# A change to a kernel

A Trainium2 kernel in raw Bass. Each change is traced through the code before it is run; then its result is given, and at the end why.

## The inputs

From the reference program:

~~~python
kernel_name = 'mk_prb_d1_jaxref_r4_b26716'
_drawn_inputs = setup_inputs
def setup_inputs(seed: int=0):
    np.random.seed(seed)
    _w = jnp.asarray
    def _L0_attn_setup():
        import jax, jax.numpy as jnp
        import numpy as np
        import math
        D_MODEL = 512
        NUM_HEADS = 16
        HEAD_DIM = D_MODEL // NUM_HEADS
        key = jax.random.key(seed)
        k_x, k_wqkv, k_bqkv, k_wo, k_bo = jax.random.split(key, 5)
        B, S = (2, 512)
        scale = 1.0 / math.sqrt(D_MODEL)
        return {'x': jax.random.normal(k_x, (B, S, D_MODEL), dtype=jnp.float32), 'w_qkv': jax.random.normal(k_wqkv, (3 * D_MODEL, D_MODEL), dtype=jnp.float32) * scale, 'b_qkv': jax.random.normal(k_bqkv, (3 * D_MODEL,), dtype=jnp.float32) * 0.01, 'w_out': jax.random.normal(k_wo, (D_MODEL, D_MODEL), dtype=jnp.float32) * scale, 'b_out': jax.random.normal(k_bo, (D_MODEL,), dtype=jnp.float32) * 0.01}
    _L0_attn_in = _L0_attn_setup()
    def _L0_ffn_setup():
        import jax, jax.numpy as jnp
        import numpy as np
        HIDDEN = 512
        INTER = 1408
        B, S = (2, 512)
        def _ternary(key, shape):
            return jax.random.randint(key, shape, -1, 2).astype(jnp.float32)
        key = jax.random.key(seed)
        ks = jax.random.split(key, 7)
        x = jax.random.normal(ks[0], (B, S, HIDDEN), dtype=jnp.float32)
        gate_w = _ternary(ks[1], (INTER, HIDDEN))
        up_w = _ternary(ks[2], (INTER, HIDDEN))
        down_w = _ternary(ks[3], (HIDDEN, INTER))
        gate_s = jax.random.uniform(ks[4], (INTER,), minval=0.01, maxval=0.1, dtype=jnp.float32)
        up_s = jax.random.uniform(ks[5], (INTER,), minval=0.01, maxval=0.1, dtype=jnp.float32)
        down_s = jax.random.uniform(ks[6], (HIDDEN,), minval=0.01, maxval=0.1, dtype=jnp.float32)
        return {'x': x, 'gate_w': gate_w, 'up_w': up_w, 'down_w': down_w, 'gate_s': gate_s, 'up_s': up_s, 'down_s': down_s}
    _L0_ffn_in = _L0_ffn_setup()
    _d = {'L0_attn_x': _L0_attn_in['x'], 'L0_attn_w_qkv': _L0_attn_in['w_qkv'], 'L0_attn_b_qkv': _L0_attn_in['b_qkv'], 'L0_attn_w_out': _L0_attn_in['w_out'], 'L0_attn_b_out': _L0_attn_in['b_out'], 'L0_ffn_gate_w': _L0_ffn_in['gate_w'], 'L0_ffn_up_w': _L0_ffn_in['up_w'], 'L0_ffn_down_w': _L0_ffn_in['down_w'], 'L0_ffn_gate_s': _L0_ffn_in['gate_s'], 'L0_ffn_up_s': _L0_ffn_in['up_s'], 'L0_ffn_down_s': _L0_ffn_in['down_s']}
    _x0 = _d['L0_attn_x']
    _d['L0_attn_x'] = jax.random.normal(jax.random.fold_in(jax.random.key(seed), 1), (16, 512, 512), dtype=_x0.dtype)
    del _x0
    return _d
def setup_inputs(seed=0):
    import zlib
    import numpy as np
    out = dict(_drawn_inputs(seed))
    spreads = {}
    factors = {'L0_attn_b_qkv': 8.0, 'L0_attn_b_out': 8.0}
    for name, (base, spread) in spreads.items():
        noise = np.random.default_rng([zlib.crc32(name.encode()), seed]).standard_normal(out[name].shape)
        drawn = base * np.exp(spread * noise) if base else spread * noise
        out[name] = jnp.asarray(drawn.astype(out[name].dtype))
    for name, factor in factors.items():
        out[name] = (out[name] * factor).astype(out[name].dtype)
    return out
~~~

## The kernel

This version passes the check below. Parts that the changes do not touch are left out, as marked.

~~~python
from contextlib import ExitStack
import math
import concourse.bass as bass
from concourse import mybir
F32 = mybir.dt.float32
F16 = mybir.dt.float16
I32 = mybir.dt.int32
ALU = mybir.AluOpType
ACT = mybir.ActivationFunctionType
AX = mybir.AxisListType.X
ABSMAX = bass.bass_isa.ReduceOp.absmax
P = 128
B, S, D = 16, 512, 512
H, HD = 16, 32
FF = 1408
EPS = 1e-5
DC = D // P
TT = S // P
# ... lines 19 to 21 left out
HG = P // HD
KQ = 3 * HD
MROWS = 2
KS_ROWS = KQ + MROWS
MSCALE = 1024.0
BIGHALF = 32768.0
OW = 66
HSHIFT = 2.0 ** -7
PW = 1280
POFF = [0, 512, 1024, 896]
# ... lines 32 to 34 left out
ITEMS = [("v", 2), ("v", 3)]
for f in range(NT):
    if f in QK_BEFORE:
        ITEMS += [(kind, t) for t in QK_BEFORE[f] for kind in "qk"]
    ITEMS += [("g", f), ("u", f)]
STEPS = range(-1, H + 1)
PLACES = {-1: (4, 2, 2)} | {s: (2, 1, 1) for s in range(H - 1)}
def lay_out():
    parts = [(n, k) for n, (kind, _) in enumerate(ITEMS) for k in range(PARTS[kind])]
    placed, ends = {}, {}
    for step, counts in PLACES.items():
        for place, count in enumerate(counts):
            placed[step, place], parts = parts[:count], parts[count:]
            for n, k in placed[step, place]:
                if k == PARTS[ITEMS[n][0]] - 1:
                    ends.setdefault((step, place), []).append(n)
    assert not parts
    return placed, ends
PLACED, ENDS = lay_out()
def qk_count(kind, t):
    return 2 * t + (kind == "k") + 1
STACK_DMAS = 6
PER = dict(
    qk_ready=QK, v_ready=TT, max_scores_ready=3 * H, max_rows_ready=H, scores_ready=H, pv_ready=H,
    gate_ready=NT, up_ready=NT, down_ready=TT, proj_ready=TT, attn_turned=DC, x_turned=DC,
    qk_hi=QK, v_hi=TT, max_stored=H, exp_done=H, p_hi=H, o_lo_part=H, tanh_done=NT, h_hi=NT,
# ... lines 61 to 67 stand in the diff
    stacked3=16 * STACK_DMAS * DC, x_loaded=16, res_loaded=16 * TT,
    out_stored=16 * TT,
)
LN_SEMS = {"ln_stats", "ln_moments", "ln_vareps", "ln_norm", "ln_hi", "ln_lo", "ln_rstd", "x_loaded",
           "x_turned", "x_t_done"}
QKV, GATE, UP, OUT, DOWN = range(5)
WIDTHS = [E3, FF, FF, D, D]
CHUNKS = [DC, DC, DC, DC, NT]
WB = 512
BLOCKS = [c * w // WB for c, w in zip(CHUNKS, WIDTHS)]
FIRST_BLOCK = [sum(BLOCKS[:i]) for i in range(5)]
GROUP, LAG = 2, 4
GROUPS = [[(FIRST_BLOCK[i] + j, min(GROUP, BLOCKS[i] - j)) for j in range(0, BLOCKS[i], GROUP)]
          for i in range(5)]
MAX_COL = {QKV: 0, "hidden": 1, GATE: 2, UP: 3, OUT: 4, DOWN: 5, "bias": 6}
def groups_until(i):
    return sum(len(g) for g in GROUPS[:i + 1])
def at(b, name, n):
    return b * PER[name] + n
def block_program(nc, x, w_qkv_t, b_qkv, w_out_t, b_out, gate_t, up_t, down_t, gate_s, up_s, down_s, out):
    with ExitStack() as ctx:
        def sb(name, shape, dt=F32):
            return ctx.enter_context(nc.sbuf_tensor(name, shape, dt))
        x_t = sb("x_t", [P, DC, 2, S], F16)
        n_stack, n_v, n_p, n_h, n_o = H * S, TT * H * OW, 8 * PW, 2 * NT * S, 2 * TT * D
        n_weights = 2 * WB * sum(BLOCKS)
        memory = sb("memory", [P, n_weights + 2 * n_stack + n_v + n_p + n_h + n_o], F16)
        stage = sb("stage", [P, 2, 2, 2, S], F16)
        hidden_tmp = sb("hidden_tmp", [P, 2, S])
        bout_bc = sb("bout_bc", [P, D])
        downs_bc = sb("downs_bc", [P, D])
        bv_bc = sb("bv_bc", [P, D])
        ident = sb("ident", [P, P], F16)
        big_ident = sb("big_ident", [P, P], F16)
        future = sb("future", [P, P], F16)
        bqk = sb("bqk", [P, QK])
        gs = sb("gs", [P, NT])
        us = sb("us", [P, NT])
        tanh_scale = sb("tanh_scale", [P, NT])
        h_scale = sb("h_scale", [P, NT])
        amax = sb("amax", [P, 8])
        part_max = sb("part_max", [P, 4])
        amax_all = sb("amax_all", [P, 8])
        two = sb("two", [P, 8])
        inv = sb("inv", [P, 8])
        cst = sb("cst", [P, 8])
        lo_block = sb("lo_block", [P, BLOCKS[GATE] + BLOCKS[UP]])
        lo_max = sb("lo_max", [P, 2])
        lo_flag = sb("lo_flag", [P, 2])
        stats = sb("stats", [P, TT, 6])
        moments = sb("moments", [P, TT, 2])
# ... lines 119 to 131 stand in the diff
        o_vv = o_qs + n_stack
        o_p = o_vv + n_v
        o_oh = o_p + n_p
        def area(offset, n):
            return memory[:, offset:offset + n]
        ks = area(o_ks, n_stack).rearrange("p (s n) -> p s n", s=H)
        qs = area(o_qs, n_stack).rearrange("p (s n) -> p s n", s=H)
        vv = area(o_vv, n_v).rearrange("p (k h w) -> p k h w", k=TT, h=H)
        p32 = [area(o_p + 2 * PW * i, 2 * PW).bitcast(F32) for i in range(2)]
        p32_blocks = [area(o_p + 2 * PW * i, 2 * 3 * 512).bitcast(F32)
                      .rearrange("p (a n) -> p a n", a=3)[:, :, 0:P] for i in range(2)]
        ph = [area(o_p + 4 * PW + PW * i, PW) for i in range(2)]
        pl = [area(o_p + 6 * PW + PW * i, PW) for i in range(2)]
        h_all = area(o_ht, n_h).rearrange("p (i w n) -> p i w n", i=NT, w=2)
        o_hl = area(o_oh, n_o).rearrange("p (w t n) -> p w t n", w=2, t=TT)
        o_t = area(o_qs, 2 * DC * S).rearrange("p (c w n) -> p c w n", c=DC, w=2)
        ffn_out = area(o_qs + 2 * DC * S, 2 * TT * D).bitcast(F32).rearrange("p (t n) -> p t n", t=TT)
        res = area(o_vv, 2 * TT * D).bitcast(F32).rearrange("p (t n) -> p t n", t=TT)
        x_in = area(o_p, 2 * TT * D).bitcast(F32).rearrange("p (t n) -> p t n", t=TT)
        x_hl = area(o_p + 2 * TT * D, 2 * TT * D).rearrange("p (w t n) -> p w t n", w=2, t=TT)
        def h_t(w, f, toks=slice(0, S)):
            return h_all[:, NT - 1 - f, w, toks]
# ... lines 154 to 157 left out
        def weight(i, w, chunk, cols):
            at_col = chunk * WIDTHS[i] + cols.start
            block, col = FIRST_BLOCK[i] + at_col // WB, at_col % WB
            n = cols.stop - cols.start
# ... lines 162 to 164 left out
        sem = {n: ctx.enter_context(nc.semaphore(n)) for n in PER}
# ... lines 166 to 193 left out
        def _(sp):
# ... lines 195 to 209 left out
            def row(b, last):
                for t in range(DC):
                    for j in range(HG):
# ... lines 213 to 215 left out
                        for side, dst in enumerate([qs, ks]):
# ... lines 217 to 219 left out
                            for g in range(3):
                                part = [(0, 0, 1), (0, 1, 0)][side][g]
                                sp.dma_start(dst[g * HD:(g + 1) * HD, t * HG + j, :],
                                             stage[j * HD:(j + 1) * HD, t % 2, side, part, :])\
                                  .then_inc(sem[name], 16)
                sp.wait_ge(sem["pv_ready"], at(b, "pv_ready", H))
                if not last:
                    sp.dma_start(x_in, x[b + 1].rearrange("(t p) n -> p t n", p=P)).then_inc(sem["x_loaded"], 16)
                for t in range(TT):
                    sp.dma_start(res[:, t, :], x[b].rearrange("(t p) n -> p t n", p=P)[:, t, :])\
                      .then_inc(sem["res_loaded"], 16)
                for t in range(TT):
                    sp.wait_ge(sem["out_added"], at(b, "out_added", t + 1))
                    sp.dma_start(out[b].rearrange("(t p) n -> p t n", p=P)[:, t, :], res[:, t, :])\
# ... lines 234 to 240 left out
        def _(pe):
            def mm(o, l, r, start, stop):
                return nc.tensor.matmul(o, lhsT=l, rhs=r, start=start, stop=stop, skip_group_check=True)
            def turn_x(b):
# ... lines 245 to 247 left out
                for c in range(DC):
                    for w in range(2):
                        for t in range(TT):
                            last = nc.tensor.transpose(
                                ps[:, 4 + c, :].bitcast(F16)[:, w * S + t * P:w * S + (t + 1) * P],
# ... lines 253 to 266 left out
            def row(b, first, last_row):
                def qk_part(bank, kind, t, k):
                    a, v = [(0, 0), (1, 0), (0, 1)][k]
                    col = (t + (DC if kind == "k" else 0)) * P
                    for c in range(DC):
                        last = mm(ps[:, bank, :], weight(QKV, a, c, slice(col, col + P)), x_t[:, c, v, :],
# ... lines 273 to 275 left out
                def v_part(bank, t, k):
                    a, v = [(0, 0), (1, 0), (0, 1)][k]
                    for c in range(DC):
                        last = mm(ps[:, bank, :], x_t[:, c, v, t * P:(t + 1) * P], weight(QKV, a, c, slice(2 * D, E3)),
# ... lines 280 to 282 left out
                def ffn_part(bank, i, f, k, name):
                    cols = slice(f * P, (f + 1) * P)
                    for c in range(DC):
                        last = mm(ps[:, bank, :], weight(i, 0, c, cols), x_t[:, c, k, :], k == 0 and c == 0,
# ... lines 287 to 289 left out
                    else:
                        with pe.If(has_lo["gate, up"] != 0):
                            for c in range(DC):
                                mm(ps[:, bank, :], weight(i, 1, c, cols), x_t[:, c, 0, :], False, False)
                def bank_read(n):
                    if n < 2:
                        return
                    kind, i = ITEMS[n - 2]
                    if kind == "v":
                        pe.wait_ge(sem["v_biased"], at(b, "v_biased", i + 1))
                    elif kind == "g":
                        pe.wait_ge(sem["gated"], at(b, "gated", i + 1))
                    elif kind == "u":
# ... lines 303 to 305 left out
                def fill(step, place):
                    for n, k in PLACED.get((step, place), []):
                        kind, i = ITEMS[n]
                        bank = 6 + n % 2
                        if first and k == 0 and (kind, i) == ("g", 0):
                            ffn_weights_ready()
                        if k == 0:
                            bank_read(n)
                        if kind == "v":
                            v_part(bank, i, k)
                        elif kind in "qk":
                            qk_part(bank, kind, i, k)
                        elif kind == "g":
                            ffn_part(bank, GATE, i, k, "gate_ready")
                        else:
                            ffn_part(bank, UP, i, k, "up_ready")
                pe.wait_ge(sem["x_t_done"], at(b, "x_t_done", DC))
                if first:
# ... lines 324 to 330 stand in the diff
                    for k in range(3):
                        v_part(4 + t, t, k)
                def scores_for_max(s, val):
                    name = f"stacked{s % HG}"
# ... lines 335 to 341 stand in the diff
                    for n, (qts) in enumerate([(3,), (0, 2), (1,)]):
                        if n == 2 and val >= 0:
                            values(val)
                        if n == 2 and s > 0:
                            pe.wait_ge(sem["exp_done"], at(b, "exp_done", s))
                        for qt in qts:
                            bank, col = AOFF[qt]
                            w = (qt + 1) * P
                            mm(ps[:, bank, col:col + w], qs[0:KQ, s, qt * P:(qt + 1) * P],
                               ks[0:KQ, s, 0:w], True, False)
                            last = mm(ps[:, bank, col + w - P:col + w], big_ident[:, :], future[:, :], False, True)
                        last.then_inc(sem["max_scores_ready"], 1)
                def max_rows(s):
                    pe.wait_ge(sem["max_lo"], at(b, "max_lo", s + 1))
                    for qt in range(TT):
                        last = mm(ps[0:MROWS, 3, qt * P:(qt + 1) * P], max_hl[:, qt, :], ident[:, :], True, True)
                    last.then_inc(sem["max_rows_ready"], 1)
                def scores(s):
                    pe.wait_ge(sem["max_stored"], at(b, "max_stored", s + 1))
                    for kt in (0, 1, 3, 2):
                        w = S - kt * P
                        last = mm(ps_flat[:, POFF[kt]:POFF[kt] + w], ks[0:KS_ROWS, s, kt * P:(kt + 1) * P],
                                  qs[0:KS_ROWS, s, kt * P:S], True, True)
                    last.then_inc(sem["scores_ready"], 1)
                def values(s):
                    if s == 0:
# ... lines 368 to 374 stand in the diff
                            cols = slice(POFF[kt] + (qt - kt) * P, POFF[kt] + (qt - kt + 1) * P)
                            mm(ps[:, 5, qt * OW:(qt + 1) * OW], ph[s % 2][:, cols], vv[:, kt, s, :], kt == 0, False)
                            last = mm(ps[:, 5, qt * OW:qt * OW + HD + 2], pl[s % 2][:, cols],
                                      vv[:, kt, s, 0:HD + 2], False, kt == qt)
                    last.then_inc(sem["pv_ready"], 1)
                for step in STEPS[:-2]:
                    nxt, val = step + 1, step - 1
                    scores_for_max(nxt, val)
                    fill(step, 0)
                    max_rows(nxt)
                    fill(step, 1)
                    scores(nxt)
                    fill(step, 2)
                def down(t):
                    if t == 0:
                        pe.wait_ge(sem["h_lo"], at(b, "h_lo", NT - 1))
                        pe.wait_ge(sem["exp_done"], at(b, "exp_done", H))
                        pe.wait_ge(sem["max_stored"], at(b, "max_stored", H))
                    toks = slice(t * P, (t + 1) * P)
                    groups = [range(NT - 1), range(NT - 1, NT)] if t == 0 else [range(NT)]
                    for tiles in groups:
                        if NT - 1 in tiles:
                            pe.wait_ge(sem["h_lo"], at(b, "h_lo", NT))
                        for i in tiles:
                            mm(ps[:, t, :], h_t(0, i, toks), weight(DOWN, 0, i, slice(0, D)), i == 0, False)
                        with pe.If(has_lo["down"] != 0):
                            for i in tiles:
                                mm(ps[:, t, :], h_t(0, i, toks), weight(DOWN, 1, i, slice(0, D)), False, False)
                        for i in tiles:
                            last = mm(ps[:, t, :], h_t(1, i, toks), weight(DOWN, 0, i, slice(0, D)), False, i == NT - 1)
                    last.then_inc(sem["down_ready"], 1)
                def turn_attention():
                    pe.wait_ge(sem["o_lo"], at(b, "o_lo", H))
                    pe.wait_ge(sem["hidden"], at(b, "hidden", NT))
                    for c in range(DC):
                        for w in range(2):
                            for t in range(TT):
                                last = nc.tensor.transpose(
                                    ps[:, 4 + c, :].bitcast(F16)[:, w * S + t * P:w * S + (t + 1) * P],
                                    o_hl[:, w, t, c * P:(c + 1) * P], ident[:, :])
                        last.then_inc(sem["attn_turned"], 1)
                def project(t):
                    pe.wait_ge(sem["ffn_scaled"], at(b, "ffn_scaled", t + 1))
                    if t == 0:
                        pe.wait_ge(sem["attn_t_done"], at(b, "attn_t_done", DC))
                    toks = slice(t * P, (t + 1) * P)
                    for k, (a, v) in enumerate([(0, 0), (1, 0), (0, 1)]):
                        for c in range(DC):
                            last = mm(ps[:, t, :], o_t[:, c, v, toks], weight(OUT, a, c, slice(0, D)),
                                      k == 0 and c == 0, k == 2 and c == DC - 1)
                    last.then_inc(sem["proj_ready"], 1)
                values(H - 2)
# ... lines 427 to 429 left out
                values(H - 1)
# ... lines 431 to 445 left out
        def _(act):
            def ln_hi(b):
                for t in range(TT):
                    act.wait_ge(sem["ln_norm"], at(b, "ln_norm", t + 1))
                    nc.scalar.copy(x_hl[:, 0, t, :], x_in[:, t, :]).then_inc(sem["ln_hi"], 1)
# ... lines 451 to 462 left out
            def keep_x(b, first):
                if not first:
                    act.wait_ge(sem["up_ready"], at(b - 1, "up_ready", NT))
                for c in range(DC):
                    act.wait_ge(sem["x_turned"], at(b, "x_turned", c + 1))
                    nc.scalar.copy(x_t[:, c, :, :].rearrange("p w n -> p (w n)"),
                                   ps[:, 4 + c, :].bitcast(F16)).then_inc(sem["x_t_done"], 1)
            keep_x(0, True)
            act.wait_ge(qkv_scaled, N_QKV_SCALED)
            def row(b, first, last_row):
                def qk_hi(bank, kind, t):
# ... lines 474 to 478 left out
                    nc.scalar.activation(stage[:, t % 2, int(kind == "k"), 0, :], ps[:, bank, :], ACT.Identity,
                                         bias=bqk[:, tile:tile + 1]).then_inc(sem["qk_hi"], 1)
                def v_hi(t):
# ... lines 482 to 484 left out
                    nc.scalar.copy(vv[:, t, :, 0:HD], hidden_tmp[:, t % 2, :].rearrange("p (h d) -> p h d", h=H))\
                        .then_inc(sem["v_hi"], 1)
                def tanh(bank, f):
# ... lines 488 to 490 left out
                    else:
                        act.wait_ge(sem["h_lo"], at(b, "h_lo", f - 1))
                    nc.scalar.activation(hidden_tmp[:, f % 2, :], ps[:, bank, :], ACT.Tanh,
                                         scale=tanh_scale[:, f:f + 1]).then_inc(sem["tanh_done"], 1)
                def h_hi(f):
                    act.wait_ge(sem["hidden"], at(b, "hidden", f + 1))
                    nc.scalar.copy(h_t(0, f), hidden_tmp[:, f % 2, :]).then_inc(sem["h_hi"], 1)
                def first_read(step, place):
                    for n in ENDS.get((step, place), []):
                        kind, i = ITEMS[n]
                        if kind in "qk":
                            qk_hi(6 + n % 2, kind, i)
                        elif kind == "g":
                            tanh(6 + n % 2, i)
                def second_read(step, place):
                    for n in ENDS.get((step, place), []):
                        kind, i = ITEMS[n]
                        if kind == "v":
# ... lines 509 to 514 stand in the diff
                v_hi(1)
                for step in STEPS:
                    nxt, val = step + 1, step - 1
                    first_read(step - 1, 2)
                    if 0 <= step < H:
                        act.wait_ge(sem["masked"], at(b, "masked", step + 1))
                        if step >= 2:
                            act.wait_ge(sem["pv_ready"], at(b, "pv_ready", step - 1))
                        nc.scalar.copy(ph[step % 2], p32[step % 2]).then_inc(sem["p_hi"], 1)
                    if 0 <= val:
                        act.wait_ge(sem["pv_ready"], at(b, "pv_ready", val + 1))
                        if val:
                            act.wait_ge(sem["o_sum"], at(b, "o_sum", val))
                        nc.scalar.copy(o_lo_sb[:, :, :], ps[:, 5, 0:TT * OW].rearrange(
                            "p (t w) -> p t w", t=TT)[:, :, HD + 2:OW]).then_inc(sem["o_lo_part"], 1)
                    if first and step in SPLIT_AT_START:
                        act.wait_ge(ffn_in_scaled, N_FFN_IN_SCALED)
                        split_hi(*SPLIT_AT_START[step])
                    if nxt < H:
                        act.wait_ge(sem["max_rows_ready"], at(b, "max_rows_ready", nxt + 1))
# ... lines 535 to 540 stand in the diff
                        if nxt >= 2:
                            act.wait_ge(sem["p_lo"], at(b, "p_lo", nxt - 1))
                        nc.scalar.activation(p32[nxt % 2], ps_flat[:, 0:PW], ACT.Exp,
                                             scale=cst[:, 0:1]).then_inc(sem["exp_done"], 1)
                    second_read(step, 0)
                    second_read(step, 1)
                    if first and step in SPLIT_AT_END:
                        split_hi(*SPLIT_AT_END[step])
                    if first and step + 1 in OUTS_SPLIT:
                        act.wait_ge(outs_scaled, 3)
                        split_hi(*OUTS_SPLIT[step + 1])
                for c in range(DC):
                    act.wait_ge(sem["attn_turned"], at(b, "attn_turned", c + 1))
                    if c == 0:
                        act.wait_ge(sem["scores_ready"], at(b, "scores_ready", H))
                    nc.scalar.copy(o_t[:, c, :, :].rearrange("p w n -> p (w n)"),
                                   ps[:, 4 + c, :].bitcast(F16)).then_inc(sem["attn_t_done"], 1)
# ... lines 558 to 565 left out
        def _(dve):
# ... lines 567 to 578 left out
            def power_of_two(cols, count, done):
                v.tensor_scalar(amax_all[:, cols], amax_all[:, cols], 2.0 ** -60, None, ALU.max).then_inc(scaling, 1)
                dve.wait_ge(scaling, count + 1)
                v.tensor_scalar(two[:, cols].bitcast(I32), amax_all[:, cols].bitcast(I32), 0x7F800000, None,
                                ALU.bitwise_and).then_inc(scaling, 1)
                dve.wait_ge(scaling, count + 2)
                v.reciprocal(inv[:, cols], two[:, cols]).then_inc(done, 3)
                dve.wait_ge(done, 3)
            def split_lo(i, groups):
                for n in groups:
                    dve.wait_ge(w_hi_done, groups_until(i - 1) + n + 1)
                    block, count = GROUPS[i][n]
                    v.scalar_tensor_tensor(out=part_of(1, block, count),
                                           in0=float32_of(block, count).rearrange("p (j n) -> p j n", n=WB),
                                           scalar=inv[:, MAX_COL[i]:MAX_COL[i] + 1], in1=part_of(0, block, count),
                                           op0=ALU.mult, op1=ALU.subtract).then_inc(w_lo_done, 1)
# ... lines 595 to 600 left out
            def prepare_qkv():
                dve.wait_ge(smalls_loaded, 16 * 6)
                hid, bias = MAX_COL["hidden"], MAX_COL["bias"]
                v.tensor_tensor(h_scale[:, :], gs[:, :], us[:, :], ALU.mult).then_inc(max_found, 1)
# ... lines 605 to 617 left out
                power_of_two(slice(0, 2), 0, qkv_scaled)
                split_lo(QKV, range(len(GROUPS[QKV])))
                v.tensor_scalar(bqk[:, :], bqk[:, :], inv[:, 0:1], None, ALU.mult).then_inc(qkv_scaled, 1)
                v.tensor_scalar(bv_bc[:, :], bv_bc[:, :], inv[:, 0:1], None, ALU.mult).then_inc(qkv_scaled, 1)
                v.tensor_scalar(h_scale[:, :], h_scale[:, :], inv[:, hid:hid + 1], HSHIFT, ALU.mult, ALU.mult)\
                    .then_inc(qkv_scaled, 1)
                v.tensor_scalar(cst[:, 0:1], two[:, 0:1], two[:, 0:1], 1.0 / math.sqrt(HD), ALU.mult, ALU.mult)\
# ... lines 625 to 627 left out
            def scale_ffn_in():
                dve.wait_ge(max_reduced, 2)
                power_of_two(slice(2, 4), 2, ffn_in_scaled)
                v.tensor_scalar(tanh_scale[:, :], gs[:, :], two[:, 2:3], 0.5, ALU.mult, ALU.mult)\
                    .then_inc(ffn_in_scaled, 1)
            def scale_outs():
                dve.wait_ge(max_reduced, 3)
                power_of_two(slice(4, 6), 4, outs_scaled)
                v.tensor_tensor(cst[:, 1:2], two[:, 0:1], two[:, 4:5], ALU.mult).then_inc(outs_scaled, 1)
                v.tensor_scalar(cst[:, 2:3], two[:, 1:2], two[:, 2:3], 0.5 / HSHIFT, ALU.mult, ALU.mult)\
                    .then_inc(outs_scaled, 1)
                dve.wait_ge(outs_scaled, 5)
                v.tensor_scalar(cst[:, 2:3], cst[:, 2:3], two[:, 3:4], two[:, 5:6], ALU.mult, ALU.mult)\
                    .then_inc(outs_scaled, 1)
                dve.wait_ge(outs_scaled, 6)
            def layernorm(b):
# ... lines 644 to 650 left out
                v.tensor_scalar(vareps[:, :], moments[:, :, 1], EPS, None, ALU.add).then_inc(sem["ln_vareps"], 1)
            def normalise(b):
                dve.wait_ge(sem["ln_rstd"], at(b, "ln_rstd", 1))
                for t in range(TT):
                    v.tensor_scalar(x_in[:, t, :], x_in[:, t, :], moments[:, t, 0:1], rstd[:, t:t + 1],
                                    ALU.subtract, ALU.mult).then_inc(sem["ln_norm"], 1)
                for t in range(TT):
                    dve.wait_ge(sem["ln_norm"], at(b, "ln_norm", t + 1))
                    dve.wait_ge(sem["ln_hi"], at(b, "ln_hi", t + 1))
                    v.tensor_tensor(x_hl[:, 1, t, :], x_in[:, t, :], x_hl[:, 0, t, :], ALU.subtract)\
# ... lines 661 to 664 left out
            def row(b, first, last_row):
                def qk_lo(bank, kind, t):
# ... lines 667 to 669 left out
                    v.scalar_tensor_tensor(out=stage[:, t % 2, int(kind == "k"), 1, :], in0=ps[:, bank, :],
                                           scalar=bqk[:, tile:tile + 1],
                                           in1=stage[:, t % 2, int(kind == "k"), 0, :],
                                           op0=ALU.add, op1=ALU.subtract).then_inc(sem["qk_lo"], 1)
                def v_bias(bank, t):
                    dve.wait_ge(sem["v_ready"], at(b, "v_ready", t + 1))
                    if t >= 2:
                        dve.wait_ge(sem["v_lo"], at(b, "v_lo", t - 1))
                    v.tensor_tensor(hidden_tmp[:, t % 2, :], ps[:, bank, :], bv_bc[:, :], ALU.add)\
                        .then_inc(sem["v_biased"], 1)
                def v_lo(t):
                    dve.wait_ge(sem["v_hi"], at(b, "v_hi", t + 1))
                    v.tensor_tensor(vv[:, t, :, HD + 2:OW],
                                    hidden_tmp[:, t % 2, :].rearrange("p (h d) -> p h d", h=H),
                                    vv[:, t, :, 0:HD], ALU.subtract).then_inc(sem["v_lo"], 1)
                def gated(bank, f):
                    dve.wait_ge(sem["tanh_done"], at(b, "tanh_done", f + 1))
                    v.scalar_tensor_tensor(out=hidden_tmp[:, f % 2, :], in0=hidden_tmp[:, f % 2, :], scalar=1.0,
                                           in1=ps[:, bank, :], op0=ALU.add, op1=ALU.mult).then_inc(sem["gated"], 1)
                def hidden(bank, f):
                    dve.wait_ge(sem["gated"], at(b, "gated", f + 1))
                    dve.wait_ge(sem["up_ready"], at(b, "up_ready", f + 1))
# ... lines 692 to 701 stand in the diff
                        bank = 6 + n % 2
                        if kind == "v":
                            v_bias(bank, i)
                        elif kind in "qk":
                            qk_lo(bank, kind, i)
                        elif kind == "g":
                            gated(bank, i)
                        else:
                            hidden(bank, i)
                def second_read(step, place):
                    for n in ENDS.get((step, place), []):
# ... lines 713 to 751 stand in the diff
                qk_lo(1, "k", 0)
                if first:
                    reduce_max(UP, 1, 3)
                for t in range(2):
                    v_bias(4 + t, t)
                for t in range(2):
                    v_lo(t)
                if first:
                    reduce_max(UP, 2, 3)
                for step in STEPS[:-2]:
                    nxt, val = step + 1, step - 1
                    row_max(nxt)
                    if first and step in SPLIT_AT_START:
                        if step == -1:
                            scale_ffn_in()
                        split_lo(*SPLIT_AT_START[step])
                    if first and step == FFN_FLAG_STEP:
                        dve.wait_ge(w_lo_done, groups_until(UP))
                        find_lo(0, FIRST_BLOCK[GATE], BLOCKS[GATE] + BLOCKS[UP], 0)
                    first_read(step - 1, 2)
                    second_read(step - 1, 0)
                    second_read(step - 1, 1)
                    if 0 <= val:
# ... lines 775 to 780 stand in the diff
                    if first and step in DOWN_MAX_STEPS:
                        reduce_max(DOWN, DOWN_MAX_STEPS.index(step), len(DOWN_MAX_STEPS))
                    if first and step == DOWN_MAX_STEPS[-1]:
                        scale_outs()
                    if first and step in SPLIT_AT_END:
                        split_lo(*SPLIT_AT_END[step])
                    if first and step in OUTS_SPLIT:
                        split_lo(*OUTS_SPLIT[step])
                    if first and step == max(OUTS_SPLIT) + 1:
                        dve.wait_ge(w_lo_done, groups_until(DOWN))
                        find_lo(1, FIRST_BLOCK[DOWN], BLOCKS[DOWN], 2)
                first_read(H - 2, 2)
                second_read(H - 2, 0)
# ... lines 794 to 807 stand in the diff
                        normalise(b + 1)
                    dve.wait_ge(sem["down_ready"], at(b, "down_ready", t + 1))
                    if t == 0:
                        dve.wait_ge(sem["scores_ready"], at(b, "scores_ready", H))
                    v.scalar_tensor_tensor(out=ffn_out[:, t, :], in0=ps[:, t, :], scalar=cst[:, 2:3],
                                           in1=downs_bc[:, :], op0=ALU.mult, op1=ALU.mult)\
                        .then_inc(sem["ffn_scaled"], 1)
                    if t == 0:
                        attention_out(H - 1)
# ... lines 817 to 824 stand in the diff
                row(b, False, False)
            row(B - 1, False, True)
        @block.gpsimd
        def _(pool):
            g = nc.gpsimd
            g.memset(ident[:, :], 0.0).then_inc(consts_done, 1)
            g.memset(big_ident[:, :], 0.0).then_inc(consts_done, 1)
            g.memset(future[:, :], 0.0).then_inc(consts_done, 1)
            g.memset(minus_half[:, :], -0.5).then_inc(consts_done, 1)
            pool.wait_ge(consts_done, 4)
            g.affine_select(out=ident[:, :], in_=ident[:, :], compare_op=ALU.not_equal, fill=1.0, base=0,
                            pattern=[[-1, P]], channel_multiplier=1).then_inc(consts_done, 1)
            g.affine_select(out=big_ident[:, :], in_=big_ident[:, :], compare_op=ALU.not_equal, fill=BIGHALF,
                            base=0, pattern=[[-1, P]], channel_multiplier=1).then_inc(consts_done, 1)
            g.affine_select(out=future[:, :], in_=future[:, :], compare_op=ALU.is_ge, fill=-BIGHALF,
                            base=0, pattern=[[-1, P]], channel_multiplier=1).then_inc(consts_done, 1)
            def all_max(cols, count):
                pool.wait_ge(batch_ready, count)
                g.partition_all_reduce(amax_all[:, cols], amax[:, cols], P, ABSMAX).then_inc(max_reduced, 1)
# ... lines 844 to 846 left out
                g.partition_all_reduce(lo_flag[:, col:col + 1], lo_max[:, col:col + 1], P, ABSMAX)\
                    .then_inc(flags_done, 1)
                pool.wait_ge(flags_done, col + 1)
            def rstd_of(b):
                pool.wait_ge(sem["ln_vareps"], at(b, "ln_vareps", 1))
                g.tensor_tensor(rstd[:, :], vareps[:, :], minus_half[:, :], ALU.pow).then_inc(sem["ln_rstd"], 1)
            rstd_of(0)
            pool.wait_ge(consts_done, N_CONSTS - 1)
            pool.wait_ge(sem["ln_rstd"], 1)
            g.memset(ks[KQ:KS_ROWS, :, :], MSCALE).then_inc(consts_done, 1)
            pool.wait_ge(consts_done, N_CONSTS)
            all_max(slice(0, 2), 1)
            def row(b, first, last_row):
                if not (isinstance(b, int) and b == 0):
                    pool.wait_ge(sem["out_stored"], at(b - 1, "out_stored", 16 * TT))
                edge = vv[:, :, :, HD:HD + 2].rearrange("p k h w -> p (k h) w")
# ... lines 863 to 868 stand in the diff
                        pool.wait_ge(sem["pv_ready"], at(b, "pv_ready", s - 1))
                    g.tensor_tensor(pl[s % 2], p32[s % 2], ph[s % 2], ALU.subtract).then_inc(sem["p_lo"], 1)
                for s in range(H + 1):
                    if first and s == 0:
                        pool.wait_ge(sem["ones_set"], 1)
# ... lines 874 to 879 stand in the diff
                        all_lo(0, 2)
                    if first and s == DOWN_MAX_STEPS[-1] + 1:
                        all_max(slice(4, 6), 5)
                    if first and s == max(OUTS_SPLIT) + 2:
                        all_lo(1, 4)
                    if s < H:
                        pool.wait_ge(sem["exp_done"], at(b, "exp_done", s + 1)).then_inc(wait_over["pool"], 1)
                        blocks = p32_blocks[s % 2]
                        g.affine_select(out=blocks, in_=blocks, compare_op=ALU.is_ge, fill=0.0, base=0,
                                        pattern=[[0, 3], [1, P]], channel_multiplier=-1)
                        part = p32[s % 2][:, POFF[3]:POFF[3] + P]
                        g.affine_select(out=part, in_=part, compare_op=ALU.is_ge, fill=0.0, base=0,
                                        pattern=[[1, P]], channel_multiplier=-1).then_inc(sem["masked"], 1)
                if not last_row:
                    rstd_of(b + 1)
                for t in range(TT):
# ... lines 896 to 901 stand in the diff
            row(B - 1, False, True)
def kernel(L0_attn_x, L0_attn_w_qkv, L0_attn_b_qkv, L0_attn_w_out, L0_attn_b_out, L0_ffn_gate_w, L0_ffn_up_w,
           L0_ffn_down_w, L0_ffn_gate_s, L0_ffn_up_s, L0_ffn_down_s):
    import numpy as np
    import concourse.bacc as bacc
    from concourse.bass_utils import run_bass_kernel_spmd
    nc = bacc.Bacc("TRN2", target_bir_lowering=False, num_devices=1, dynamic_dma_scratch_size=2048)
    arrays = {
        "x": L0_attn_x, "w_qkv_t": np.asarray(L0_attn_w_qkv).T, "b_qkv": L0_attn_b_qkv,
        "w_out_t": np.asarray(L0_attn_w_out).T, "b_out": L0_attn_b_out,
        "gate_t": np.asarray(L0_ffn_gate_w).T, "up_t": np.asarray(L0_ffn_up_w).T,
        "down_t": np.asarray(L0_ffn_down_w).T,
        "gate_s": L0_ffn_gate_s, "up_s": L0_ffn_up_s, "down_s": L0_ffn_down_s,
    }
    arrays = {k: np.ascontiguousarray(a) for k, a in arrays.items()}
    args = {k: nc.dram_tensor(k, a.shape, F32, kind="ExternalInput").ap() for k, a in arrays.items()}
# ... lines 918 to 921 left out
~~~

## The check

Each version is built for the chip and then run in the instruction-level simulator with its race detector on. The run must end, and the outputs must be finite and agree with the reference within bounds. A version can fail by a data race, a semaphore race, a deadlock, NaN or inf, wrong values, a read of memory that it has not written, or a refusal by the build. The simulator fills memory that was never written with NaN and refuses most reads of bytes that still belong to an earlier tile.

## Change 1, to the kernel above

~~~diff
--- before.py
+++ after.py
@@ -61,7 +61,7 @@
     attn_t_done=DC, x_t_done=DC,
     qk_lo=QK, v_biased=TT, v_lo=TT, block_max=4 * H, max_hi=H, max_lo=H, gated=NT, hidden=NT, h_lo=NT,
     o_recip=H, o_sum=H, o_norm=H, o_hi=H, o_lo=H,
-    ffn_scaled=TT, both_added=TT, out_added=TT,
+    ffn_scaled=TT, x_plus_ffn=TT, out_added=TT,
     ln_stats=TT, ln_moments=TT, ln_vareps=1, ln_norm=TT, ln_hi=TT, ln_lo=TT, ln_rstd=1,
     masked=H, p_lo=H, ones_set=1, x_plus_bias=TT,
     stacked0=16 * STACK_DMAS * DC, stacked1=16 * STACK_DMAS * DC, stacked2=16 * STACK_DMAS * DC,
@@ -119,13 +119,12 @@
         vareps = sb("vareps", [P, TT])
         minus_half = sb("minus_half", [P, TT])
         rstd = sb("rstd", [P, TT])
-        minus_max = sb("minus_max", [P, TT])
         max_hl = sb("max_hl", [P, TT, 2], F16)
         o_lo_sb = sb("o_lo_sb", [P, TT, HD])
-        o_tmp = sb("o_tmp", [P, TT, HD])
         l_recip = sb("l_recip", [P, TT])
         ps = ctx.enter_context(nc.psum_tensor("ps", [P, 8, 512], F32))
         ps_flat = ps[:, :, :].rearrange("p b n -> p (b n)")
+        minus_max = ps[:, 3, 0:TT]
         o_ht = n_weights
         o_ks = o_ht + n_h
         o_qs = o_ks + n_stack
@@ -324,7 +323,7 @@
                     pe.wait_ge(consts_done, N_CONSTS)
                 for n, kind in enumerate("qk"):
                     if not first:
-                        pe.wait_ge(sem["both_added"], at(b - 1, "both_added", n + 1))
+                        pe.wait_ge(sem["out_added"], at(b - 1, "out_added", n + 1))
                     for k in range(3):
                         qk_part(n, kind, 0, k)
                 for t in range(2):
@@ -335,7 +334,7 @@
                     pe.wait_ge(sem[name], at(b, name, 16 * STACK_DMAS * (s // HG + 1)))
                     if s == 0:
                         if not first:
-                            pe.wait_ge(sem["both_added"], at(b - 1, "both_added", 4))
+                            pe.wait_ge(sem["out_added"], at(b - 1, "out_added", 4))
                         pe.wait_ge(sem["v_biased"], at(b, "v_biased", 1))
                     else:
                         pe.wait_ge(sem["max_stored"], at(b, "max_stored", s))
@@ -368,7 +367,7 @@
                         pe.wait_ge(sem["v_lo"], at(b, "v_lo", TT))
                         pe.wait_ge(sem["ones_set"], at(b, "ones_set", 1))
                     else:
-                        pe.wait_ge(sem["o_sum"], at(b, "o_sum", s))
+                        pe.wait_ge(sem["o_lo"], at(b, "o_lo", s))
                     pe.wait_ge(sem["p_lo"], at(b, "p_lo", s + 1))
                     for qt in range(TT):
                         for kt in range(qt + 1):
@@ -509,6 +508,10 @@
                             v_hi(i)
                         elif kind == "u":
                             h_hi(i)
+                def o_hi(h):
+                    act.wait_ge(sem["o_norm"], at(b, "o_norm", h + 1))
+                    nc.scalar.copy(o_hl[:, 0, :, h * HD:(h + 1) * HD], ps[:, 5, 0:TT * OW].rearrange(
+                        "p (t w) -> p t w", t=TT)[:, :, 0:HD]).then_inc(sem["o_hi"], 1)
                 qk_hi(0, "q", 0)
                 qk_hi(1, "k", 0)
                 v_hi(0)
@@ -535,6 +538,8 @@
                         nc.scalar.copy(qs[KQ:KS_ROWS, nxt, :], ps[0:MROWS, 3, :]).then_inc(sem["max_stored"], 1)
                     first_read(step, 0)
                     second_read(step - 1, 2)
+                    if 0 <= val:
+                        o_hi(val)
                     first_read(step, 1)
                     if nxt < H:
                         act.wait_ge(sem["scores_ready"], at(b, "scores_ready", nxt + 1))
@@ -692,10 +697,6 @@
                     v.scalar_tensor_tensor(out=hidden_tmp[:, f % 2, :], in0=hidden_tmp[:, f % 2, :],
                                            scalar=h_scale[:, f:f + 1], in1=ps[:, bank, :], op0=ALU.mult,
                                            op1=ALU.mult).then_inc(sem["hidden"], 1)
-                def h_lo(f):
-                    dve.wait_ge(sem["h_hi"], at(b, "h_hi", f + 1))
-                    v.tensor_tensor(h_t(1, f), hidden_tmp[:, f % 2, :], h_t(0, f), ALU.subtract)\
-                        .then_inc(sem["h_lo"], 1)
                 def first_read(step, place):
                     for n in ENDS.get((step, place), []):
                         kind, i = ITEMS[n]
@@ -713,39 +714,38 @@
                         kind, i = ITEMS[n]
                         if kind == "v":
                             v_lo(i)
-                        elif kind == "u":
-                            h_lo(i)
                 def row_max(s):
                     for n, qts in enumerate([(3,), (0, 2), (1,)]):
                         dve.wait_ge(sem["max_scores_ready"], at(b, "max_scores_ready", 3 * s + n + 1))
                         for qt in qts:
                             bank, col = AOFF[qt]
+                            if n == 1:
+                                dve.wait_ge(sem["block_max"], at(b, "block_max", 4 * s + 1))
                             v.tensor_reduce(minus_max[:, qt:qt + 1], ps[:, bank, col:col + (qt + 1) * P], AX,
                                             ALU.max, negate=True).then_inc(sem["block_max"], 1)
                     dve.wait_ge(sem["block_max"], at(b, "block_max", 4 * s + 4))
-                    v.tensor_scalar(max_hl[:, :, 0], minus_max[:, :], 1.0 / MSCALE, None, ALU.mult)\
+                    v.tensor_scalar(max_hl[:, :, 0], minus_max, 1.0 / MSCALE, None, ALU.mult)\
                         .then_inc(sem["max_hi"], 1)
                     dve.wait_ge(sem["max_hi"], at(b, "max_hi", s + 1))
-                    v.scalar_tensor_tensor(out=max_hl[:, :, 1], in0=minus_max[:, :], scalar=1.0 / MSCALE,
+                    v.scalar_tensor_tensor(out=max_hl[:, :, 1], in0=minus_max, scalar=1.0 / MSCALE,
                                            in1=max_hl[:, :, 0], op0=ALU.mult, op1=ALU.subtract)\
                         .then_inc(sem["max_lo"], 1)
                 def attention_out(h):
                     o_ps = ps[:, 5, 0:TT * OW].rearrange("p (t w) -> p t w", t=TT)
-                    cols = slice(h * HD, (h + 1) * HD)
                     dve.wait_ge(sem["o_lo_part"], at(b, "o_lo_part", h + 1))
                     v.reciprocal(l_recip[:, :], o_ps[:, :, HD]).then_inc(sem["o_recip"], 1)
-                    v.tensor_tensor(o_tmp[:, :, :], o_ps[:, :, 0:HD], o_lo_sb[:, :, :], ALU.add)\
+                    v.tensor_tensor(o_ps[:, :, 0:HD], o_ps[:, :, 0:HD], o_lo_sb[:, :, :], ALU.add)\
                         .then_inc(sem["o_sum"], 1)
                     dve.wait_ge(sem["o_sum"], at(b, "o_sum", h + 1))
-                    v.tensor_tensor(o_tmp[:, :, :], o_tmp[:, :, :],
+                    v.tensor_tensor(o_ps[:, :, 0:HD], o_ps[:, :, 0:HD],
                                     l_recip[:, :].unsqueeze(2).to_broadcast([P, TT, HD]), ALU.mult)\
                         .then_inc(sem["o_norm"], 1)
-                    dve.wait_ge(sem["o_norm"], at(b, "o_norm", h + 1))
-                    v.tensor_copy(o_hl[:, 0, :, cols], o_tmp[:, :, :]).then_inc(sem["o_hi"], 1)
+                def attention_out_lo(h):
+                    o_ps = ps[:, 5, 0:TT * OW].rearrange("p (t w) -> p t w", t=TT)
+                    cols = slice(h * HD, (h + 1) * HD)
                     dve.wait_ge(sem["o_hi"], at(b, "o_hi", h + 1))
-                    v.tensor_tensor(o_hl[:, 1, :, cols], o_tmp[:, :, :], o_hl[:, 0, :, cols], ALU.subtract)\
+                    v.tensor_tensor(o_hl[:, 1, :, cols], o_ps[:, :, 0:HD], o_hl[:, 0, :, cols], ALU.subtract)\
                         .then_inc(sem["o_lo"], 1)
-                    dve.wait_ge(sem["o_lo"], at(b, "o_lo", h + 1))
                 qk_lo(0, "q", 0)
                 if first:
                     reduce_max(UP, 0, 3)
@@ -775,6 +775,8 @@
                         attention_out(val)
                     first_read(step, 0)
                     second_read(step - 1, 2)
+                    if 0 <= val:
+                        attention_out_lo(val)
                     first_read(step, 1)
                     if first and step == OUT_MAX_STEP:
                         reduce_max(OUT, 0, 1)
@@ -794,14 +796,12 @@
                 second_read(H - 2, 1)
                 second_read(H - 2, 2)
                 attention_out(H - 2)
+                attention_out_lo(H - 2)
                 def combine(t):
                     dve.wait_ge(sem["proj_ready"], at(b, "proj_ready", t + 1))
-                    v.scalar_tensor_tensor(out=ffn_out[:, t, :], in0=ps[:, t, :], scalar=cst[:, 1:2],
-                                           in1=ffn_out[:, t, :], op0=ALU.mult, op1=ALU.add)\
-                        .then_inc(sem["both_added"], 1)
-                    dve.wait_ge(sem["both_added"], at(b, "both_added", t + 1))
-                    dve.wait_ge(sem["x_plus_bias"], at(b, "x_plus_bias", t + 1))
-                    v.tensor_tensor(res[:, t, :], res[:, t, :], ffn_out[:, t, :], ALU.add)\
+                    dve.wait_ge(sem["x_plus_ffn"], at(b, "x_plus_ffn", t + 1))
+                    v.scalar_tensor_tensor(out=res[:, t, :], in0=ps[:, t, :], scalar=cst[:, 1:2],
+                                           in1=res[:, t, :], op0=ALU.mult, op1=ALU.add)\
                         .then_inc(sem["out_added"], 1)
                 for t in range(TT):
                     if t == 3 and not last_row:
@@ -817,8 +817,6 @@
                     if t == 2 and not last_row:
                         layernorm(b + 1)
                 for t in range(TT):
-                    if t == 0:
-                        dve.wait_ge(sem["ffn_scaled"], at(b, "ffn_scaled", TT))
                     combine(t)
             row(0, True, False)
             with dve.Fori(1, B - 1) as b:
@@ -863,6 +861,10 @@
                 pool.wait_ge(sem["x_t_done"], at(b, "x_t_done", DC)).then_inc(wait_over["pool"], 1)
                 g.memset(edge[:, :, 1:2], 0.0)
                 g.memset(edge[:, :, 0:1], 1.0).then_inc(sem["ones_set"], 1)
+                def h_lo(f):
+                    pool.wait_ge(sem["h_hi"], at(b, "h_hi", f + 1))
+                    g.tensor_tensor(h_t(1, f), hidden_tmp[:, f % 2, :], h_t(0, f), ALU.subtract)\
+                        .then_inc(sem["h_lo"], 1)
                 def p_lo(s):
                     pool.wait_ge(sem["p_hi"], at(b, "p_hi", s + 1))
                     if s >= 2:
@@ -874,6 +876,10 @@
                         all_max(slice(2, 4), 3)
                     if s >= 1:
                         p_lo(s - 1)
+                    for place in range(3):
+                        for n in ENDS.get((s - 2, place), []):
+                            if ITEMS[n][0] == "u":
+                                h_lo(ITEMS[n][1])
                     if first and s in (FFN_FLAG_STEP + 1, DOWN_MAX_STEPS[-1] + 1, max(OUTS_SPLIT) + 2):
                         pool.wait_ge(sem["p_lo"], s)
                     if first and s == FFN_FLAG_STEP + 1:
@@ -896,6 +902,11 @@
                     pool.wait_ge(sem["res_loaded"], at(b, "res_loaded", 16 * TT))
                     g.tensor_tensor(res[:, t, :], res[:, t, :], bout_bc[:, :], ALU.add)\
                         .then_inc(sem["x_plus_bias"], 1)
+                for t in range(TT):
+                    pool.wait_ge(sem["x_plus_bias"], at(b, "x_plus_bias", t + 1))
+                    pool.wait_ge(sem["ffn_scaled"], at(b, "ffn_scaled", t + 1))
+                    g.tensor_tensor(res[:, t, :], res[:, t, :], ffn_out[:, t, :], ALU.add)\
+                        .then_inc(sem["x_plus_ffn"], 1)
             row(0, True, False)
             with pool.Fori(1, B - 1) as b:
                 row(b, False, False)
~~~

### Trace

1. The hunks in order.
 - PER: `both_added` becomes `x_plus_ffn`.
 - Buffers: SBUF `minus_max` and `o_tmp` go; `minus_max = ps[:, 3, 0:TT]`, PSUM bank 3, columns 0 to 3.
 - PE row start and `scores_for_max`: waits on `both_added` become `out_added`.
 - PE `values`: wait on `o_sum` becomes `o_lo`.
 - ACT: new `o_hi(h)`, bank 5 into `o_hl[:, 0]`, called per step for `0 <= val`.
 - DVE: `h_lo` removed, with its call in `second_read`.
 - DVE `row_max`: a wait on `block_max` for n == 1; operands are PSUM `minus_max`.
 - DVE `attention_out`: sum and norm in place in bank 5; the tail becomes `attention_out_lo(h)`.
 - DVE loop: `attention_out_lo(val)`; after it `attention_out_lo(H - 2)`.
 - DVE `combine`: one instruction over `ps[:, t, :]` and `res`; a wait on `ffn_scaled` goes.
 - Pool: new `h_lo`, its calls at s for ENDS of s - 2, and a loop that increments `x_plus_ffn`.

2. Bank 3 as `minus_max`. AOFF is left out. The banks can be narrowed: groups n = 0 and 1 start without waiting for `exp_done`, which guards banks 0 to 2, and s = 0 waits for `v_biased` 1 (bank 4) and the fourth combine (bank 3). So they use banks 3 and 4. Does a store of a maximum destroy unread scores? The new wait `block_max >= 4*s + 1` makes qt 0 and 2 follow the qt 3 reduce, which fits qt 3 in bank 3; its own result lands only once its input is reduced. The offsets themselves are not printed. PE next writes bank 3 in `max_rows(s)`, behind `max_lo` s + 1, and `scores_for_max(s + 1)` waits for `max_stored` s + 1. ACT reads bank 3 between those two. The accesses are ordered.

3. Legality. `tensor_reduce` writes fp32 to PSUM, a 4-byte dtype as the Trainium skill requires in "PSUM — Partial Sum Buffer". The two reads of `minus_max` have one PSUM tensor each, the other being SBUF `max_hl`. The sum takes bank 5 and `o_lo_sb`, the norm bank 5 and `l_recip`, the low part bank 5 and `o_hl`. Pool's `h_lo` and residual add touch SBUF only. No operand is illegal.

4. `out_added` in place of `both_added`. The new `combine(t)` reads bank t and increments `out_added`, so PE's waits n + 1 and 4 guard banks 0, 1 and 3. It waits for `x_plus_ffn` t + 1, raised on Pool behind `x_plus_bias` t + 1 and `ffn_scaled` t + 1, which also covers the removed `ffn_scaled` wait.

5. Bank 5 for a middle head, h = 5. PE `values(5)` increments `pv_ready` to 6. ACT copies the low columns and raises `o_lo_part` to 6. DVE takes the reciprocal, the sum (`o_sum` 6) and the norm (`o_norm` 6). ACT `o_hi(5)` waits for 6 and raises `o_hi` to 6. DVE `attention_out_lo(5)` waits for it and raises `o_lo` to 6. PE `values(6)` waits for `o_lo` 6. Each access to bank 5 is separated by a semaphore. The reciprocal reads column HD, which the sum does not write.

6. Do these waits cycle in the loop? PE step 7 runs `values(6)` and needs `o_lo` 6, made at DVE step 6 after `first_read(6, 0)` and ACT's `o_hi(5)`. ACT step 6 reaches that call after `max_rows(7)` and `fill(6, 0)`, both in PE step 6. DVE's `hidden` in `first_read(6, 0)` needs `gated`, which needs `tanh_done`, which ACT raises before `o_hi(5)`. No cycle there.

7. `h_lo` on Pool. The part counts are 6 for v, 18 for q and k, 44 for g and u: 68, equal to 8 + 15 * 4. From the end of u(f - 2) to the end of g(f) there are at least 6 parts. Pool serves an end at step e in s = e + 2, after `p_hi` e + 2, which ACT raises in step e + 1. `tanh(f)` waits for `h_lo` f - 1.
 - g(f) ending at place 2 of step S has offset 3; u(f - 2) ended at step S - 1, offset 1 or earlier. ACT reads it in step S + 1 before that step's `p_hi`, with `p_hi` at S + 1, and e + 2 = S + 1 is met.
 - Offset 2 gives e = S - 1, needing `p_hi` S + 1, raised earlier in ACT step S. Offsets 0 and 1 give S - 2.
 The last u (f = 10) ends at step 14, served at s = 16, which `range(H + 1)` includes. `h_lo` reaches 11.

8. `hidden_tmp` across batches: DVE's `v_bias` of batch b + 1 waits for `v_ready`, which PE makes after `down` in batch b, and that waited for `h_lo` NT. The Pool read is ordered before it.

9. The last heads. DVE's loop covers `STEPS[:-2]`, steps -1 to 14, so val runs to 13. Calls of `attention_out`: 0 to 13, then `attention_out(H - 2)`, then `attention_out(H - 1)` under `if t == 0:`. That is 16. Calls of `attention_out_lo`: 0 to 13 in the loop, then `attention_out_lo(H - 2)`. That is 15. Is there one for H - 1?

10. The place to look is after `attention_out(H - 1)`. Old lines 808 to 816 are printed, from `normalise(b + 1)` to `attention_out(H - 1)`. Line 817 is `if t == 2 and not last_row:`, in the final DVE hunk, whose header gives 817 on both sides, so nothing was inserted between. The following lines are `layernorm(b + 1)` and the loop of `combine(t)`. Left-out lines are unchanged and cannot call the new name. The call for head 15 does not exist.

11. Consequence in batch 0. The only increment of `o_lo` is in `attention_out_lo`, so it stops at 15. The old `attention_out` raised it for head 15 too, giving 16. `turn_attention` opens with `pe.wait_ge(sem["o_lo"], at(b, "o_lo", H))`, value 16. ACT does run `o_hi(15)`, as its STEPS includes 16, but that raises `o_hi`, not `o_lo`. PE stops there. Its call stands in left-out lines, yet ACT's wait for `attn_turned` has no other producer. `proj_ready` never comes, DVE stays in `combine(0)`, SP stays on `out_added`. Batch 1 cannot start and supply a later increment.

12. Is anything met before that? `values(15)` needs `o_lo` 15, made by `attention_out_lo(14)`: ACT step 15 gives `o_lo_part` 15 after `values(14)`, then `h_hi(10)`, then `o_hi(14)`. It passes. Reuse of `l_recip` and `o_lo_sb` is held by the chain of step 5. Pool's late read of `ffn_out` against the next batch's stacking falls in batch 1, which is never reached.

13. Weighing: the missing sixteenth increment of `o_lo` is certain on every schedule and is met at the end of batch 0's attention. No race was found ahead of it; the only soft spot is the unprinted AOFF. The forecast is a hang, with PE waiting for 16 on a semaphore that stays at 15.

Verdict before the run: it deadlocks (chance of passing: 2 in 100).

### Result

The version deadlocked.

~~~text
DeadlockException: Deadlock detected!
simulate(): machine quiescent with 7 timeline(s) still parked — deadlock:
  Core 0: DVE waits for ACT, ACT waits for PE, PE waits for DVE.
  The program has branches, so an instruction said to be still to come may never run.
  Core 0: DVE is stuck at I-6857 (TensorTensor, kernel.py:665): ln_hi (Sem143) is 4 and must be >= 5. ACT I-5511 (TensorCopy, kernel.py:449) would add 1, but comes 5 instructions after I-5502, where ACT is stuck; 7 more instructions would add to it.
  Core 0: ACT is stuck at I-5502 (EventSemaphore, just before kernel.py:561): attn_turned (Sem110) is 0 and must be >= 1. PE I-1912 (Matmult, kernel.py:411) would add 1, but comes 8 instructions after I-1904, where PE is stuck; 11 more instructions would add to it.
  Core 0: PE is stuck at I-1904 (EventSemaphore, just before kernel.py:411): o_lo (Sem135) is 15 and must be >= 16. DVE I-7019 (TensorTensor, kernel.py:747) would add 1, but comes 79 instructions after I-6857, where DVE is stuck; 29 more instructions would add to it.
  Core 0: PL is stuck at I-8225 (TensorTensor, kernel.py:908): ffn_scaled (Sem136) is 3 and must be >= 4. DVE I-6868 (TensorScalarPtr, kernel.py:812) would add 1, but comes 7 instructions after I-6857, where DVE is stuck; 8 more instructions would add to it.
  Core 0: SP is stuck at I-187 (DMACopy, kernel.py:232): out_added (Sem138) is 0 and must be >= 1. DVE I-6871 (TensorScalarPtr, kernel.py:803) would add 1, but comes 9 instructions after I-6857, where DVE is stuck; 11 more instructions would add to it.
~~~

## Trying a fix

Step 9 counts this fault and step 11 its consequence: PE at I-1904 finds `o_lo` at 15 and needs 16, so ACT lacks `attn_turned` 1 and DVE `ln_hi` 5. `attention_out_lo(H - 1)` must run before `normalise(b + 1)`; directly behind `attention_out(H - 1)` suffices.

~~~diff
--- before.py
+++ after.py
@@ -815,4 +815,5 @@
                     if t == 0:
                         attention_out(H - 1)
+                        attention_out_lo(H - 1)
                     if t == 2 and not last_row:
                         layernorm(b + 1)
~~~

`o_lo` reaches 16 per batch. The new call waits for `o_hi` 16, which ACT raises in step 16 after `o_norm` 16 and before it waits for `attn_turned`, so no new cycle forms. PE overwrites bank 5 only after `o_lo` 16. The remaining risk is a fault in the batch tail or a later batch, reached only now; `out_added` and `x_plus_ffn` appear to order the shared areas there, though some waits are unprinted. Chance of passing: 88 in 100.

The patched version passed the check.

The run confirms the count in all batches, with no hidden second fault in the simulator; the patched version was not run on a chip. The patch cures the fault and writes head 15's missing low part of `o_hl`. At this place DVE waits for ACT's `o_hi` before it turns to `down_ready` 2. Any later point that still precedes the `t == 3` call of `normalise(b + 1)` would also do. The forecast's doubt over unprinted waits was a guess at left-out lines.

## Why change 1 failed

The deciding rule is that a wait for at least 16 never ends when only 15 increments can be reached. The count comes from the code, and the message bears it out. Before the change, `attention_out` raised `o_lo` itself, so every call of it, head 15's included, supplied the increment.

A chip would hang too (not run): the Trainium skill's "Debugging Trainium Hangs" names unsatisfiable semaphore waits as a cause.

The trace in hindsight. The forecast was right, and by the real cause; steps 9 to 11 decided it.

Step 11 is false in "DVE stays in `combine(0)`": DVE stops earlier, in `normalise(b + 1)` at t = 3, with `ln_hi` 4 of 5. The position of ACT's `ln_hi` call for the next batch was in left-out lines.

Step 2 rested on the unprinted AOFF, and step 12 put Pool's late read of `ffn_out` aside as unreached. The patched version keeps both and passes the race detector; that settles nothing about the chip. `ffn_scaled` at 3 shows that `down(0)` completed; it waits for `h_lo` 11, so step 7's count holds.

To carry over. When a helper that raises a semaphore is split in two, count the calls of each half over the loop and over every call after it, and compare the half that keeps the increment with the largest value any engine waits for.
